# A change to a kernel

A Trainium2 kernel in raw Bass. Each change is traced through the code before it is run; then its result is given, and at the end why.

## The inputs

From the reference program:

~~~python
kernel_name = 'mk_conv_preact_d1_conv_nchw256_54c41c'
_drawn_inputs = setup_inputs
def setup_inputs(seed: int = 0):
    np.random.seed(seed)
    _w = jnp.asarray
    def _rec_inputs():
        import jax
        import jax.numpy as jnp
        _gk = jax.random.key(seed)
        x = -0.0003957 + 1 * jax.random.normal(jax.random.fold_in(_gk, 1), (64, 256, 28, 28), jnp.float32)
        return x
    x = _rec_inputs()
    def _L0_conv_setup():
        import jax, jax.numpy as jnp
        import numpy as np
        from jax import lax
        K = 8
        SCALE = 100.0
        @jax.custom_vjp
        def bin_w(x):
            return jnp.sign(x)
        def _bin_w_fwd(x):
            return (jnp.sign(x), None)
        def _bin_w_bwd(_, g):
            return (g,)
        bin_w.defvjp(_bin_w_fwd, _bin_w_bwd)
        @jax.custom_vjp
        def bin_a(x):
            return jnp.sign(x)
        def _bin_a_fwd(x):
            return (jnp.sign(x), x)
        def _bin_a_bwd(x, g):
            return (g * jnp.clip(2.0 - jnp.abs(2.0 * x), 0.0, None),)
        bin_a.defvjp(_bin_a_fwd, _bin_a_bwd)
        @jax.custom_vjp
        def sdp(m, z, rv):
            return (rv @ z)[0] + m
        def _sdp_fwd(m, z, rv):
            return ((rv @ z)[0] + m, rv)
        def _sdp_bwd(rv, g):
            grad_m = g
            grad_z = rv.T @ g[None, :] * np.sqrt(SCALE)
            return (grad_m, grad_z, jnp.zeros_like(rv))
        sdp.defvjp(_sdp_fwd, _sdp_bwd)
        def _forward(x, M, Z, alpha, rv):
            N = M.size
            m = M.reshape(N)
            z = Z.reshape(K, N)
            A = m * m + jnp.sum(z * z, axis=0) / SCALE
            inv = lax.rsqrt(A)
            m_used = m + lax.stop_gradient(m * inv - m)
            z_used = z + lax.stop_gradient(z * inv - z)
            w = sdp(m_used, z_used, rv)
            bw = bin_w(w).reshape(M.shape)
            ba = bin_a(x)
            out = lax.conv_general_dilated(ba, bw, window_strides=(1, 1), padding=((1, 1), (1, 1)), dimension_numbers=('NCHW', 'OIHW', 'NCHW'))
            return out * alpha
        key = jax.random.key(seed)
        k1, k2, k3, k4, k5 = jax.random.split(key, 5)
        x = jax.random.normal(k1, (64, 256, 28, 28), dtype=jnp.float32)
        M = jax.random.normal(k2, (256, 256, 3, 3), dtype=jnp.float32)
        Z = jax.random.normal(k3, (8, 256, 256, 3, 3), dtype=jnp.float32)
        alpha = jax.random.uniform(k4, (256, 1, 1), dtype=jnp.float32)
        rv = jax.random.normal(k5, (1, 8), dtype=jnp.float32) * np.float32(1.0 / np.sqrt(SCALE))
        return {'x': x, 'M': M, 'Z': Z, 'alpha': alpha, 'rv': rv}
    _L0_conv_all = _L0_conv_setup()
    _L0_conv_in = {k: v for k, v in _L0_conv_all.items() if k in ('M', 'Z', 'alpha', 'rv', )}
    del _L0_conv_all
    return {
        "x": x,
        "L0_conv_M": _L0_conv_in["M"],
        "L0_conv_Z": _L0_conv_in["Z"],
        "L0_conv_alpha": _L0_conv_in["alpha"],
        "L0_conv_rv": _L0_conv_in["rv"],
    }
def setup_inputs(seed=0):
    import zlib
    import numpy as np
    out = dict(_drawn_inputs(seed))
    spreads = {}
    factors = {}
    for name, (base, spread) in spreads.items():
        noise = np.random.default_rng([zlib.crc32(name.encode()), seed]).standard_normal(out[name].shape)
        drawn = base * np.exp(spread * noise) if base else spread * noise
        out[name] = jnp.asarray(drawn.astype(out[name].dtype))
    for name, factor in factors.items():
        out[name] = (out[name] * factor).astype(out[name].dtype)
    return out
~~~

## The kernel

This version passes the check below. Parts that the changes do not touch are left out, as marked.

~~~python
from contextlib import ExitStack
import concourse.bass as bass
from concourse import mybir
P = 128
ALU = mybir.AluOpType
ACT = mybir.ActivationFunctionType
BF16 = mybir.dt.bfloat16
F32 = mybir.dt.float32
F32R = mybir.dt.float32r
I32 = mybir.dt.int32
I16 = mybir.dt.int16
U16 = mybir.dt.uint16
GROUPS = 32
GN_EPS = 1e-5
# ... lines 15 to 28 stand in the diff
def conv_preact(nc, x, M, Z, alpha, rv, out):
    N, C, H, W = x.shape
# ... lines 31 to 41 stand in the diff
    CW = CB * TAPS
    UNITS = HALVES * CI // CB
    LOADS = UNITS // 2
    PARTS = P // CB
    GROUP_UNITS = UNITS // HALVES
    CPG = C // GROUPS
    INV_LAG = 2
    SIGN_LAG = 3
    BUILD_AT = GROUP_UNITS + SIGN_LAG
    TAP_ROUNDS = 3
    QUAD = 32
    KQ = P // QUAD
# ... lines 54 to 60 stand in the diff
    m_v = M.rearrange("o i a b -> o (i a b)")
    alpha_v = alpha.rearrange("(h p) a b -> h p (a b)", p=P)
    with ExitStack() as ctx:
        def sb(name, shape, dt):
            return ctx.enter_context(nc.sbuf_tensor(name, shape, dt))
        def psum(name, shape, dt):
# ... lines 67 to 85 stand in the diff
        one = sb("one", [P, P], F32)
        hundredth = sb("hundredth", [P, QUAD], F32)
        select = sb("select", [P, KQ, QUAD], F32)
# ... lines 89 to 108 stand in the diff
        stored = [sem(f"stored{i}") for i in range(SLOTS)]
        const_step = sem("const_step")
        borders_zero = sem("borders_zero")
        mix_step = sem("mix_step")
        z_squares_done = sem("z_squares_done")
        m_squares_done = sem("m_squares_done")
        q_done = sem("q_done")
# ... lines 116 to 122 left out
        act_sums_done = sem("act_sums_done")
        dve_sums_done = sem("dve_sums_done")
        bn_step = sem("bn_step")
        grp_done = sem("grp_done")
        grp_copied = sem("grp_copied")
        var_step = sem("var_step")
        var_done = sem("var_done")
        rstd_done = sem("rstd_done")
        shift_done = sem("shift_done")
        signs_done = sem("signs_done")
        first_done = sem("first_done")
        rest_done = sem("rest_done")
        part_done = sem("part_done")
        whole_done = sem("whole_done")
        low_done = sem("low_done")
        out_done = sem("out_done")
        def need(eng, s, value):
# ... lines 140 to 149 stand in the diff
            sp.dma_start(rv_sb[:], rv.to_broadcast([P, K])).then_inc(consts_loaded, 16)
            for h in range(HALVES):
                sp.dma_start(alpha_sb[:, h:h + 1], alpha_v[h]).then_inc(consts_loaded, 16)
            def load_weights(c):
                b, h = divmod(c, HALVES)
                need(sp, q_done, 2 * (c - ZR + 1))
                need(sp, z_squares_done, 2 * (c - ZR + 1))
                need(sp, m_squares_done, 2 * (c - ZR + 1))
                cols = slice(b * 2 * CW, (b + 1) * 2 * CW)
                for kq in range(K // KQ):
                    for j in range(KQ):
# ... lines 161 to 188 stand in the diff
                pe.wait_ge(z_loaded[c // 2 % ZR], Z_DMAS * (c // 2 // ZR + 1))
                need(pe, w_done, c - 2)
                cols = slice(c % 2 * CW, (c % 2 + 1) * CW)
                for kq in range(K // KQ):
                    for j in range(KQ):
                        pe.matmul(q_ps[c % 3][j * QUAD:(j + 1) * QUAD, 0:CW], mix[:, kq],
                                  z_sb[:, c // 2 % ZR, kq, j, cols], start=kq == 0, stop=False)
                for j in range(KQ):
                    mm = pe.matmul(q_ps[c % 3][j * QUAD:(j + 1) * QUAD, 0:CW], one[:, j * QUAD:(j + 1) * QUAD],
                                   m_sb[:, c // 2 % ZR, cols], start=False, stop=True)
                mm.then_inc(q_done, 1)
            def unit_a(c):
                pe.wait_ge(z_squares_done, c + 1)
                need(pe, inv_done, c - 1)
                for kq in range(K // KQ):
                    for j in range(KQ):
                        pe.matmul(a_ps[c % 2][j * QUAD:(j + 1) * QUAD, 0:CW], hundredth[:],
                                  z_sq[:, c % SQ, kq * KQ + j], start=kq == 0, stop=False)
                pe.wait_ge(m_squares_done, c + 1)
                for j in range(KQ):
                    mm = pe.matmul(a_ps[c % 2][j * QUAD:(j + 1) * QUAD, 0:CW], one[:, j * QUAD:(j + 1) * QUAD],
                                   m_sq[:, c % SQ], start=False, stop=True)
                mm.then_inc(a_done, 1)
            def pack_taps(ch):
                pe.wait_ge(w_sign_done, GROUP_UNITS * (ch + 1))
                v = [w_sign[:, ch, h].rearrange("p (i t) -> p t i", t=TAPS) for h in range(HALVES)]
                for g in range(TAP_ROUNDS):
                    n = ch * TAP_ROUNDS + g
                    if n >= 2:
                        pe.wait_ge(act_wts_done, n // 2)
                        need(pe, dve_wts_done, (n - 1) // 2)
                    for t in range(TAPS // TAP_ROUNDS):
                        tap = g * (TAPS // TAP_ROUNDS) + t
                        o = taps_ps[n % 2][:, t * P:(t + 1) * P]
                        pe.matmul(o, v[0][:, tap, :], ident[:, 0], start=t == 0, stop=False, skip_group_check=True)
# ... lines 224 to 251 stand in the diff
                unit_q(c)
                if c >= 1:
                    unit_a(c - 1)
# ... lines 255 to 276 stand in the diff
                act.wait_ge(z_loaded[c // 2 % ZR], Z_DMAS * (c // 2 // ZR + 1))
                need(act, a_done, c - SQ + 1)
                z = z_sb[:, c // 2 % ZR].rearrange("p q j f -> p (q j) f")[:, :, c % 2 * CW:(c % 2 + 1) * CW]
                nc.scalar.activation(z_sq[:, c % SQ], z, ACT.Square).then_inc(z_squares_done, 1)
            def unit_inv(c):
                act.wait_ge(a_done, c + 1)
                need(act, w_done, c - QR + 1)
                nc.scalar.activation(inv[:, c % QR], a_ps[c % 2][:, 0:CW],
                                     ACT.Abs_reciprocal_sqrt).then_inc(inv_done, 1)
            def unit_sign(c):
                act.wait_ge(w_done, c + 1)
                b, h = divmod(c // 2, HALVES)
                ch, slot = divmod(b * 2 + c % 2, PARTS)
                nc.scalar.activation(w_sign[:, ch, h, slot * CW:(slot + 1) * CW], w[:, c % QR],
                                     ACT.Sign).then_inc(w_sign_done, 1)
            def copy_taps(n):
                ch, g = divmod(n, TAP_ROUNDS)
                act.wait_ge(taps_done, n + 1)
# ... lines 295 to 329 stand in the diff
                    unit_inv(c - INV_LAG)
                if c >= SIGN_LAG:
                    unit_sign(c - SIGN_LAG)
# ... lines 333 to 369 stand in the diff
            def after(ins):
                made[0] += 1
                ins.then_inc(const_step, 1)
                pool.wait_ge(const_step, made[0])
            after(nc.gpsimd.memset(select[:], 0.0))
            for k in range(KQ):
                after(nc.gpsimd.affine_select(out=select[:, k], in_=select[:, k], compare_op=ALU.not_equal, fill=1.0,
                                              base=-k, pattern=[[-KQ, QUAD]], channel_multiplier=1))
# ... lines 378 to 381 left out
            after(nc.gpsimd.affine_select(out=hundredth[:], in_=hundredth[:], compare_op=ALU.is_ge, fill=0.0, base=0,
                                          pattern=[[-KQ, QUAD]], channel_multiplier=1))
            after(nc.gpsimd.affine_select(out=hundredth[:], in_=hundredth[:], compare_op=ALU.is_ge, fill=0.0,
                                          base=KQ - 1, pattern=[[KQ, QUAD]], channel_multiplier=-1))
            for k, value in enumerate((1.0, PACK + 1.0, -1.0)):
                after(nc.gpsimd.memset(ident[:, k], 0.0))
                after(nc.gpsimd.affine_select(out=ident[:, k], in_=ident[:, k], compare_op=ALU.not_equal, fill=value,
                                              base=0, pattern=[[-1, P]], channel_multiplier=1))
            v = average[:].rearrange("p (g c) -> p g c", c=CPG)
            after(nc.gpsimd.memset(average[:], 1.0 / CPG))
            after(nc.gpsimd.affine_select(out=v, in_=v, compare_op=ALU.is_ge, fill=0.0, base=0,
                                          pattern=[[-CPG, P // CPG], [0, CPG]], channel_multiplier=1))
# ... lines 394 to 413 stand in the diff
            dve.wait_ge(consts_loaded, 16 * (1 + HALVES))
            dve.wait_ge(const_step, 1 + KQ)
            for kq in range(K // KQ):
                nc.vector.tensor_scalar(mix[:, kq], select[:, 0], rv_sb[:, kq * KQ:kq * KQ + 1], None,
                                        ALU.mult).then_inc(mix_step, 1)
            for k in range(1, KQ):
                for kq in range(K // KQ):
                    dve.wait_ge(mix_step, (k - 1) * (K // KQ) + kq + 1)
                    nc.vector.scalar_tensor_tensor(out=mix[:, kq], in0=select[:, k],
                                                   scalar=rv_sb[:, kq * KQ + k:kq * KQ + k + 1], in1=mix[:, kq],
                                                   op0=ALU.mult, op1=ALU.add).then_inc(mix_step, 1)
            def unit_m_squares(c):
                dve.wait_ge(z_loaded[c // 2 % ZR], Z_DMAS * (c // 2 // ZR + 1))
                need(dve, a_done, c - SQ + 1)
                m = m_sb[:, c // 2 % ZR, c % 2 * CW:(c % 2 + 1) * CW]
                nc.vector.tensor_tensor(m_sq[:, c % SQ], m, m, ALU.mult).then_inc(m_squares_done, 1)
            def unit_w(c):
                dve.wait_ge(inv_done, c + 1)
                dve.wait_ge(q_done, c + 1)
                need(dve, w_sign_done, c - QR + 1)
                nc.vector.tensor_tensor(w[:, c % QR], q_ps[c % 3][:, 0:CW], inv[:, c % QR],
                                        ALU.mult).then_inc(w_done, 1)
            def copy_taps(n):
                ch, g = divmod(n, TAP_ROUNDS)
                dve.wait_ge(taps_done, n + 1)
# ... lines 439 to 498 stand in the diff
                    unit_w(c - INV_LAG)
# ... lines 500 to 545 stand in the diff
    import concourse.bacc as _bacc
    from concourse import mybir as _mybir
    from concourse.bass_utils import run_bass_kernel_spmd as _run
    nc = _bacc.Bacc("TRN2", target_bir_lowering=False, num_devices=1)
    arrays, args = {}, []
    for name in _INS:
# ... lines 552 to 558 left out
~~~

## The check

Each version is built for the chip and then run in the instruction-level simulator with its race detector on. The run must end, and the outputs must be finite and agree with the reference within bounds. A version can fail by a data race, a semaphore race, a deadlock, NaN or inf, wrong values, a read of memory that it has not written, or a refusal by the build. The simulator fills memory that was never written with NaN and refuses most reads of bytes that still belong to an earlier tile.

## Change 1, to the kernel above

~~~diff
--- before.py
+++ after.py
@@ -15,14 +15,12 @@
 Z_SCALE = 100.0
 PACK = 4095
 FRACTION = 65536.0
-SLOTS = 9
-LOAD_LEAD = 7
-STAT_LEAD = 3
-GROUP_LEAD = 2
-SIGN_LEAD = 1
-OUT_LAG = 2
-RING = 3
+TRI = 3
+BODY = 4
+TOP = 16
 SPLIT = 14
+STAT_LEAD = 2
+OWN_SLOTS = 4
 ZR = 3
 SQ = 2
 QR = 4
@@ -31,11 +29,17 @@
     K, CO, CI, KH, KW = Z.shape
     HALVES = C // P
     assert H == W and HALVES == 2 and CO == C and CI == C and KH == 3 and KW == 3
-    assert SLOTS % RING == 0 and N % SLOTS == 1 and N > 3 * SLOTS
+    TRIPLES = N // TRI
+    BODIES = TRIPLES // BODY
+    assert N % TRI == 1 and TRIPLES % BODY == 1 and BODIES > 3 and BODY % 2 == 0
     assert SPLIT * P < PACK / 2 and 9 * C - SPLIT * P < PACK / 2 and 9 * C * (PACK + 1) < 2 ** 24
     PIX = H * W
-    TR = H // 2
-    HALF_PIX = TR * W
+    HALF_PIX = PIX // 2
+    SIDE = (H - TOP) // 2
+    TILES = TRI + 2
+    TOP_PIX = TOP * W
+    SIDE_PIX = SIDE * W
+    SLOTS = TRI * BODY
     PH, PW = H + 2, W + 2
     TAPS = KH * KW
     CB = 32
@@ -54,7 +58,9 @@
     CONST_STEPS = 2 * 4 + 3 + 3 + 1 + KQ
     Z_DMAS = 16 * (K // KQ * KQ + 1)
     PRODUCTS = HALVES * TAPS
-    BODIES = N // SLOTS
+    EARLY = TRI * STAT_LEAD
+    Z_FLOATS = ZR * K * 2 * CW
+    X_FLOATS = max(SLOTS * HALVES * PIX, OWN_SLOTS * HALVES * PIX + Z_FLOATS)
     x_v = x.rearrange("n (h p) a b -> n p h (a b)", p=P)
     out_v = out.rearrange("n (h p) a b -> n p h (a b)", p=P)
     z_v = Z.rearrange("(q k) (h j o) i a b -> q h o k j (i a b)", k=KQ, j=KQ, o=QUAD)
@@ -67,19 +73,14 @@
             return ctx.enter_context(nc.psum_tensor(name, shape, dt))
         def sem(name):
             return ctx.enter_context(nc.semaphore(name))
-        x_sb = sb("x_sb", [P, SLOTS, HALVES, PIX], F32)
-        signs = sb("signs", [P, RING, HALVES, PH * PW], F32R)
+        x_flat = sb("x_sb", [P, X_FLOATS], F32)
+        signs = sb("signs", [P, 2 * TRI, HALVES, PH * PW], F32R)
         wts = sb("wts", [P, HALVES, TAPS, P], F32R)
-        z_sb = sb("z_sb", [P, ZR, K // KQ, KQ, 2 * CW], F32)
         m_sb = sb("m_sb", [P, ZR, 2 * CW], F32)
-        z_sq = sb("z_sq", [P, SQ, K, CW], F32)
         m_sq = sb("m_sq", [P, SQ, CW], F32)
-        inv = sb("inv", [P, QR, CW], F32)
-        w = sb("w", [P, QR, CW], F32)
-        w_sign = sb("w_sign", [P, HALVES, HALVES, PARTS * CW], BF16)
-        part = sb("part", [P, RING, PIX], I32)
-        whole = sb("whole", [P, PIX], I32)
-        low = sb("low", [P, PIX], F32)
+        part = sb("part", [P, TILES, 512], I32)
+        whole = sb("whole", [P, 2, TRI, PIX], I32)
+        low = sb("low", [P, 2, TRI, PIX], F32)
         rv_sb = sb("rv_sb", [P, K], F32)
         alpha_sb = sb("alpha_sb", [P, HALVES], F32)
         ident = sb("ident", [P, 3, P], BF16)
@@ -89,20 +90,30 @@
         mix = sb("mix", [P, K // KQ, QUAD], F32)
         average = sb("average", [P, P], F32)
         unread = sb("unread", [P, 2, PIX], BF16)
-        bn = sb("bn", [P, RING, 2, 6], F32)
-        chan = sb("chan", [P, RING, 4], F32)
-        grp = sb("grp", [P, RING, 4], F32)
-        mean_sq = sb("mean_sq", [P, RING, 2], F32)
-        var = sb("var", [P, RING, 2], F32)
-        var_eps = sb("var_eps", [P, RING, 2], F32)
-        rstd = sb("rstd", [P, RING, 2], F32)
-        shift = sb("shift", [P, RING, 2], F32)
-        conv_ps = [psum(f"conv_ps{i}", [P, 2, 512], F32) for i in range(RING)]
+        bn = sb("bn", [P, TRI, 4, 6], F32)
+        chan = sb("chan", [P, BODY, TRI, 4], F32)
+        grp = sb("grp", [P, BODY, TRI, 4], F32)
+        mean_sq = sb("mean_sq", [P, BODY, TRI, 2], F32)
+        var = sb("var", [P, BODY, TRI, 2], F32)
+        var_eps = sb("var_eps", [P, BODY, TRI, 2], F32)
+        rstd = sb("rstd", [P, BODY, TRI, 2], F32)
+        shift = sb("shift", [P, BODY, TRI, 2], F32)
+        x_sb = x_flat[:, 0:SLOTS * HALVES * PIX].rearrange("p (s h f) -> p s h f", h=HALVES, f=PIX)
+        z_sb = x_flat[:, OWN_SLOTS * HALVES * PIX:OWN_SLOTS * HALVES * PIX + Z_FLOATS].rearrange(
+            "p (r q j f) -> p r q j f", r=ZR, q=K // KQ, j=KQ)
+        z_sq = whole[:].bitcast(F32).rearrange("p r t f -> p (r t f)")[:, 0:SQ * K * CW].rearrange(
+            "p (r k f) -> p r k f", r=SQ, k=K)
+        low_flat = low[:].rearrange("p r t f -> p (r t f)")
+        inv = low_flat[:, 0:QR * CW].rearrange("p (r f) -> p r f", r=QR)
+        w = low_flat[:, QR * CW:2 * QR * CW].rearrange("p (r f) -> p r f", r=QR)
+        w_sign = low_flat[:, 2 * QR * CW:2 * QR * CW + HALVES * PARTS * CW].bitcast(BF16).rearrange(
+            "p (c h f) -> p c h f", c=HALVES, h=HALVES)
+        conv_ps = [psum(f"conv_ps{i}", [P, 512], F32) for i in range(TILES)]
         grp_ps = psum("grp_ps", [P, 512], F32)
-        wt_ps = psum("wt_ps", [P, 512], F32)
-        q_ps = [conv_ps[0][:, 0], conv_ps[0][:, 1], conv_ps[1][:, 0]]
-        a_ps = [conv_ps[1][:, 1], conv_ps[2][:, 0]]
-        taps_ps = [wt_ps[:], conv_ps[2][:, 1]]
+        wt_ps = [psum(f"wt_ps{i}", [P, 512], F32) for i in range(2)]
+        q_ps = conv_ps[0:3]
+        a_ps = conv_ps[3:5]
+        taps_ps = wt_ps
         consts_loaded = sem("consts_loaded")
         z_loaded = [sem(f"z_loaded{i}") for i in range(ZR)]
         x_loaded = [sem(f"x_loaded{i}") for i in range(SLOTS)]
@@ -140,10 +151,28 @@
             if not (isinstance(value, int) and value <= 0):
                 eng.wait_ge(s, value)
         def bodies(eng, body):
-            body(0, SLOTS, True, False)
+            body(0, BODY, True, False)
             with eng.Fori(1, BODIES - 1, 1) as r:
-                body(r, SLOTS, False, False)
-            body(BODIES - 1, SLOTS + N % SLOTS, False, True)
+                body(r, BODY, False, False)
+            body(BODIES - 1, BODY + 1, False, True)
+        def width(t, last):
+            return 1 if last and t == BODY + 1 else 0 if last and t > BODY + 1 else TRI
+        def slot_of(t, j):
+            return (TRI * t + j) % SLOTS
+        def laps(t, j):
+            return (TRI * t + j) // SLOTS
+        def columns(b):
+            return TOP_PIX if b < TRI else TRI * SIDE_PIX if b < TILES else 2 * SIDE_PIX
+        def bank(b):
+            return b if b < TILES else 1
+        def flat_tile(v, b):
+            return v if b < TRI or b == TILES else v.rearrange("p (j f) -> p j f", j=TRI)
+        def image_tile(v, b):
+            if b < TRI:
+                return v[:, b, 0:TOP_PIX]
+            if b == TILES:
+                return v[:, 0, TOP_PIX:PIX]
+            return v[:, :, TOP_PIX + (b - TRI) * SIDE_PIX:TOP_PIX + (b - TRI + 1) * SIDE_PIX]
         block = ctx.enter_context(nc.Block())
         @block.sync
         def _(sp):
@@ -161,28 +190,35 @@
                         sp.dma_start(z_sb[:, c % ZR, kq, j],
                                      z_v[kq, h, :, :, j, cols]).then_inc(z_loaded[c % ZR], 16)
                 sp.dma_start(m_sb[:, c % ZR], m_v[h * P:(h + 1) * P, cols]).then_inc(z_loaded[c % ZR], 16)
-            def load(r, s, first):
-                lap, slot = divmod(s, SLOTS)
-                if not (first and lap == 0):
-                    sp.wait_ge(stored[slot], (r + lap) * 16)
-                sp.dma_start(x_sb[:, slot], x_v[r * SLOTS + s]).then_inc(x_loaded[slot], 16)
-            def store(r, s):
-                sp.wait_ge(out_done, (r * SLOTS + s + 1) * HALVES)
-                sp.dma_start(out_v[r * SLOTS + s], x_sb[:, s % SLOTS]).then_inc(stored[s % SLOTS], 16)
+            def load(r, t, j, first):
+                if not (first and laps(t, j) == 0):
+                    sp.wait_ge(stored[slot_of(t, j)], (r + laps(t, j)) * 16)
+                sp.dma_start(x_sb[:, slot_of(t, j)], x_v[r * SLOTS + TRI * t + j]).then_inc(x_loaded[slot_of(t, j)], 16)
+            def store(r, t, j):
+                sp.wait_ge(out_done, (r * SLOTS + TRI * t + j + 1) * HALVES)
+                sp.dma_start(out_v[r * SLOTS + TRI * t + j], x_sb[:, slot_of(t, j)]).then_inc(stored[slot_of(t, j)], 16)
             for c in range(LOADS):
                 load_weights(c)
                 if c == LOADS - 4:
-                    load(0, 0, True)
-            for s in range(1, LOAD_LEAD):
-                load(0, s, True)
+                    load(0, 0, 0, True)
+            for i in range(1, SLOTS):
+                if i == OWN_SLOTS:
+                    sp.wait_ge(q_done, UNITS)
+                    sp.wait_ge(z_squares_done, UNITS)
+                load(0, i // TRI, i % TRI, True)
             def body(r, count, first, last):
-                for s in range(count):
-                    store(r, s)
-                    if s + LOAD_LEAD < count or not last:
-                        load(r, s + LOAD_LEAD, first)
+                for t in range(count):
+                    store(r, t, 0)
+                    store(r, t, 1)
+                    if width(t + BODY, last) > 0:
+                        load(r, t + BODY, 0, first)
+                    store(r, t, 2)
+                    for j in range(1, width(t + BODY, last)):
+                        load(r, t + BODY, j, first)
             bodies(sp, body)
-            for s in range(SLOTS):
-                sp.wait_ge(stored[s], 16 * (BODIES + (1 if s < N % SLOTS else 0)))
+            store(BODIES - 1, BODY + 1, 0)
+            for n in range(SLOTS):
+                sp.wait_ge(stored[n], 16 * len(range(n, N, SLOTS)))
         @block.tensor
         def _(pe):
             def unit_q(c):
@@ -224,28 +260,35 @@
                         pe.matmul(o, v[1][:, tap, :], ident[:, 1], start=False, stop=False, skip_group_check=True)
                         mm = pe.matmul(o, v[1][:, tap, :], ident[:, 2], start=False, stop=True, skip_group_check=True)
                     mm.then_inc(taps_done, 1)
-            def group(i, s):
-                pe.wait_ge(act_sums_done, 2 * (i + 1))
-                pe.wait_ge(dve_sums_done, i + 1)
-                need(pe, grp_copied, i)
-                pe.matmul(grp_ps[:, 0:4], average[:], chan[:, s % RING], start=True, stop=True).then_inc(grp_done, 1)
-            def products(s, n0, n1):
+            def group(g, t, j0, j1, images):
+                need(pe, act_sums_done, (images - EARLY) * 2)
+                pe.wait_ge(dve_sums_done, images)
+                need(pe, grp_copied, g)
+                pe.matmul(grp_ps[:, 0:4 * (j1 - j0)], average[:],
+                          chan[:, t % BODY, j0:j1].rearrange("p j k -> p (j k)"), start=True,
+                          stop=True).then_inc(grp_done, 1)
+            def products(t, b, n0, n1):
                 for n in range(n0, n1):
                     ch, tap = divmod(n, TAPS)
                     kh, kw = divmod(tap, KW)
-                    v = signs[:, s % RING, ch].rearrange("p (a b) -> p a b", b=PW)
-                    for t in range(2):
-                        mm = pe.matmul(conv_ps[s % RING][:, t, 0:HALF_PIX], wts[:, ch, tap],
-                                       v[:, t * TR + kh:(t + 1) * TR + kh, kw:kw + W], start=n == 0,
-                                       stop=n == PRODUCTS - 1, skip_group_check=True)
+                    v = signs[:, t % 2 * TRI:(t % 2 + 1) * TRI, ch].rearrange("p j (a b) -> p j a b", b=PW)
+                    if b < TRI:
+                        e = v[:, b, kh:kh + TOP, kw:kw + W]
+                    elif b == TILES:
+                        e = v[:, 0, TOP + kh:H + kh, kw:kw + W]
+                    else:
+                        row = TOP + (b - TRI) * SIDE + kh
+                        e = v[:, :, row:row + SIDE, kw:kw + W]
+                    mm = pe.matmul(conv_ps[bank(b)][:, 0:columns(b)], wts[:, ch, tap], e, start=n == 0,
+                                   stop=n == PRODUCTS - 1, skip_group_check=True)
                 return mm
-            def first_products(i, s):
-                pe.wait_ge(signs_done, (i + 1) * HALVES)
-                need(pe, low_done, i - RING + 1)
-                products(s, 0, SPLIT).then_inc(first_done, 1)
-            def rest_products(i, s):
-                pe.wait_ge(part_done, i + 1)
-                products(s, SPLIT, PRODUCTS).then_inc(rest_done, 1)
+            def first_products(k, t, b, signed, number):
+                pe.wait_ge(signs_done, (k * TRI + signed) * HALVES)
+                need(pe, low_done, number - TILES + 1)
+                products(t, b, 0, SPLIT).then_inc(first_done, 1)
+            def rest_products(t, b, number):
+                pe.wait_ge(part_done, number + 1)
+                products(t, b, SPLIT, PRODUCTS).then_inc(rest_done, 1)
             pe.wait_ge(const_step, CONST_STEPS)
             pe.wait_ge(mix_step, K)
             for c in range(UNITS):
@@ -255,22 +298,29 @@
                 if c == BUILD_AT:
                     pack_taps(0)
                 if c == UNITS - 4:
-                    group(0, 0)
+                    group(0, 0, 0, 1, 1)
             unit_a(UNITS - 1)
             pack_taps(1)
-            group(1, 1)
+            group(1, 0, 1, TRI, TRI)
             pe.wait_ge(act_wts_done, HALVES * TAP_ROUNDS // 2)
             pe.wait_ge(dve_wts_done, HALVES * TAP_ROUNDS // 2)
             def body(r, count, first, last):
-                for s in range(count):
-                    i = r * SLOTS + s
-                    first_products(i, s)
-                    if s + GROUP_LEAD < count or not last:
-                        group(i + GROUP_LEAD, s + GROUP_LEAD)
-                    if not (first and s == 0):
-                        rest_products(i - 1, s - 1)
+                for t in range(count):
+                    k = r * BODY + t
+                    for b in range(TILES):
+                        number = k * TILES + b
+                        first_products(k, t, b, min(b + 1, TRI), number)
+                        if b == (3 if first and t == 0 else 0) and width(t + 1, last) > 0:
+                            group(k + 2, t + 1, 0, width(t + 1, last), k * TRI + TRI + width(t + 1, last))
+                        if not (first and t == 0 and b == 0):
+                            rest_products(t if b > 0 else t - 1, b - 1 if b > 0 else TILES - 1, number - 1)
             bodies(pe, body)
-            rest_products(N - 1, SLOTS + N % SLOTS - 1)
+            number = TRIPLES * TILES
+            first_products(TRIPLES, BODY + 1, 0, 1, number)
+            rest_products(BODY, TILES - 1, number - 1)
+            first_products(TRIPLES, BODY + 1, TILES, 1, number + 1)
+            rest_products(BODY + 1, 0, number)
+            rest_products(BODY + 1, TILES, number + 1)
         @block.scalar
         def _(act):
             def unit_squares(c):
@@ -295,35 +345,35 @@
                 nt = TAPS // TAP_ROUNDS
                 nc.scalar.activation(wts[:, ch, g * nt:(g + 1) * nt].rearrange("p t o -> p (t o)"),
                                      taps_ps[n % 2][:, 0:nt * P], ACT.Copy).then_inc(act_wts_done, 1)
-            def sums(r, s):
-                lap, slot = divmod(s, SLOTS)
-                act.wait_ge(x_loaded[slot], (r + lap + 1) * 16)
-                need(act, act_sums_done, (r * SLOTS + s) * 2)
-                nc.scalar.activation(unread[:, 0], x_sb[:, slot, 0], ACT.Copy, scale=1.0 / PIX,
-                                     accum_out=chan[:, s % RING, 0:1]).then_inc(act_sums_done, 1)
-                nc.scalar.activation(unread[:, 1], x_sb[:, slot, 0], ACT.Square, scale=1.0 / W,
-                                     accum_out=chan[:, s % RING, 1:2]).then_inc(act_sums_done, 1)
-            def copy_group(i, s):
-                act.wait_ge(grp_done, i + 1)
-                nc.scalar.activation(grp[:, s % RING], grp_ps[:, 0:4], ACT.Copy).then_inc(grp_copied, 1)
-            def deviation(i, s):
-                act.wait_ge(var_done, i + 1)
-                nc.scalar.activation(rstd[:, s % RING], var_eps[:, s % RING],
+            def sums(r, t, j):
+                act.wait_ge(x_loaded[slot_of(t, j)], (r + laps(t, j) + 1) * 16)
+                need(act, act_sums_done, (r * SLOTS + TRI * t + j - EARLY) * 2)
+                x0 = x_sb[:, slot_of(t, j), 0]
+                nc.scalar.activation(unread[:, 0], x0, ACT.Copy, scale=1.0 / PIX,
+                                     accum_out=chan[:, t % BODY, j, 0:1]).then_inc(act_sums_done, 1)
+                nc.scalar.activation(unread[:, 1], x0, ACT.Square, scale=1.0 / W,
+                                     accum_out=chan[:, t % BODY, j, 1:2]).then_inc(act_sums_done, 1)
+            def copy_group(g, t, j0, j1):
+                act.wait_ge(grp_done, g + 1)
+                nc.scalar.activation(grp[:, t % BODY, j0:j1].rearrange("p j k -> p (j k)"),
+                                     grp_ps[:, 0:4 * (j1 - j0)], ACT.Copy).then_inc(grp_copied, 1)
+            def deviation(g, t, j0, j1):
+                act.wait_ge(var_done, g + 1)
+                nc.scalar.activation(rstd[:, t % BODY, j0:j1], var_eps[:, t % BODY, j0:j1],
                                      ACT.Abs_reciprocal_sqrt).then_inc(rstd_done, 1)
-            def image_signs(i, s):
-                act.wait_ge(shift_done, i + 1)
-                need(act, rest_done, i - RING + 1)
+            def image_signs(k, g, t, j):
+                act.wait_ge(shift_done, g + 1)
+                need(act, rest_done, (k - 1) * TILES)
                 for h in range(HALVES):
-                    o = signs[:, s % RING, h].rearrange("p (a b) -> p a b", b=PW)[:, 1:H + 1, 1:W + 1]
-                    nc.scalar.activation(o, x_sb[:, s % SLOTS, h].rearrange("p (a b) -> p a b", b=W), ACT.Sign,
-                                         bias=shift[:, s % RING, h:h + 1],
-                                         scale=rstd[:, s % RING, h:h + 1]).then_inc(signs_done, 1)
-            def fraction(i, s):
-                act.wait_ge(first_done, i + 1)
-                need(act, whole_done, i - RING + 1)
-                nc.scalar.activation(part[:, s % RING].rearrange("p (t f) -> p t f", t=2),
-                                     conv_ps[s % RING][:, :, 0:HALF_PIX], ACT.Copy, scale=-FRACTION / PACK,
-                                     bias=FRACTION / 2).then_inc(part_done, 1)
+                    o = signs[:, t % 2 * TRI + j, h].rearrange("p (a b) -> p a b", b=PW)[:, 1:H + 1, 1:W + 1]
+                    nc.scalar.activation(o, x_sb[:, slot_of(t, j), h].rearrange("p (a b) -> p a b", b=W), ACT.Sign,
+                                         bias=shift[:, t % BODY, j, h:h + 1],
+                                         scale=rstd[:, t % BODY, j, h:h + 1]).then_inc(signs_done, 1)
+            def fraction(b, number):
+                act.wait_ge(first_done, number + 1)
+                need(act, whole_done, number - TILES + 1)
+                nc.scalar.activation(part[:, bank(b), 0:columns(b)], conv_ps[bank(b)][:, 0:columns(b)], ACT.Copy,
+                                     scale=-FRACTION / PACK, bias=FRACTION / 2).then_inc(part_done, 1)
             for c in range(UNITS):
                 unit_squares(c)
                 if c >= INV_LAG:
@@ -333,37 +383,47 @@
                 if c == BUILD_AT:
                     copy_taps(0)
                     copy_taps(2)
-                if c == UNITS - 5:
-                    sums(0, 0)
                 if c == UNITS - 3:
-                    copy_group(0, 0)
+                    copy_group(0, 0, 0, 1)
                 if c == UNITS - 2:
-                    deviation(0, 0)
+                    deviation(0, 0, 0, 1)
                     act.wait_ge(borders_zero, 1)
-                    image_signs(0, 0)
+                    image_signs(0, 0, 0, 0)
             unit_inv(UNITS - 2)
             unit_sign(UNITS - 3)
             unit_inv(UNITS - 1)
             unit_sign(UNITS - 2)
             unit_sign(UNITS - 1)
-            sums(0, 1)
             copy_taps(4)
-            copy_group(1, 1)
-            deviation(1, 1)
-            sums(0, 2)
+            copy_group(1, 0, 1, TRI)
+            deviation(1, 0, 1, TRI)
+            image_signs(0, 1, 0, 1)
             def body(r, count, first, last):
-                for s in range(count):
-                    i = r * SLOTS + s
-                    if s + SIGN_LEAD < count or not last:
-                        image_signs(i + SIGN_LEAD, s + SIGN_LEAD)
-                    if s + GROUP_LEAD < count or not last:
-                        copy_group(i + GROUP_LEAD, s + GROUP_LEAD)
-                    if s + STAT_LEAD < count or not last:
-                        sums(r, s + STAT_LEAD)
-                    if s + GROUP_LEAD < count or not last:
-                        deviation(i + GROUP_LEAD, s + GROUP_LEAD)
-                    fraction(i, s)
+                for t in range(count):
+                    k = r * BODY + t
+                    start = first and t == 0
+                    later, then = width(t + STAT_LEAD, last), width(t + 1, last)
+                    for b in range(TILES):
+                        if start and b == 0:
+                            fraction(0, 0)
+                            image_signs(0, 1, 0, 2)
+                            continue
+                        j = b - 1 if start else b
+                        if j < later:
+                            sums(r, t + STAT_LEAD, j)
+                        fraction(b, k * TILES + b)
+                        if b == (3 if start else 0):
+                            copy_group(k + 2, t + 1, 0, then)
+                        if b == (4 if start else 1):
+                            deviation(k + 2, t + 1, 0, then)
+                        if not start and 2 <= b < 2 + then:
+                            image_signs(k + 1, k + 2, t + 1, b - 2)
+                    if start:
+                        for j in range(TRI):
+                            image_signs(k + 1, k + 2, t + 1, j)
             bodies(act, body)
+            fraction(0, TRIPLES * TILES)
+            fraction(TILES, TRIPLES * TILES + 1)
         @block.gpsimd
         def _(pool):
             made = [0]
@@ -394,20 +454,20 @@
             after(nc.gpsimd.affine_select(out=v, in_=v, compare_op=ALU.is_ge, fill=0.0, base=CPG - 1,
                                           pattern=[[CPG, P // CPG], [0, CPG]], channel_multiplier=-1))
             nc.gpsimd.memset(signs[:].bitcast(F32), 0.0).then_inc(borders_zero, 1)
-            def variance(i, s):
-                pool.wait_ge(grp_copied, i + 1)
-                k = s % RING
-                n = i * 2
-                mean = grp[:, k, 0:4:2]
-                nc.gpsimd.tensor_tensor(mean_sq[:, k], mean, mean, ALU.mult).then_inc(var_step, 1)
-                pool.wait_ge(var_step, n + 1)
-                nc.gpsimd.tensor_tensor(var[:, k], grp[:, k, 1:4:2], mean_sq[:, k], ALU.subtract).then_inc(var_step, 1)
-            for s in range(GROUP_LEAD):
-                variance(s, s)
+            def variance(g, t, j0, j1):
+                pool.wait_ge(grp_copied, g + 1)
+                v = slice(j0, j1)
+                mean = grp[:, t % BODY, v, 0:4:2]
+                nc.gpsimd.tensor_tensor(mean_sq[:, t % BODY, v], mean, mean, ALU.mult).then_inc(var_step, 1)
+                pool.wait_ge(var_step, g * 2 + 1)
+                nc.gpsimd.tensor_tensor(var[:, t % BODY, v], grp[:, t % BODY, v, 1:4:2], mean_sq[:, t % BODY, v],
+                                        ALU.subtract).then_inc(var_step, 1)
+            variance(0, 0, 0, 1)
+            variance(1, 0, 1, TRI)
             def body(r, count, first, last):
-                for s in range(count):
-                    if s + GROUP_LEAD < count or not last:
-                        variance(r * SLOTS + s + GROUP_LEAD, s + GROUP_LEAD)
+                for t in range(count):
+                    if width(t + 1, last) > 0:
+                        variance(r * BODY + t + 2, t + 1, 0, width(t + 1, last))
             bodies(pool, body)
         @block.vector
         def _(dve):
@@ -439,60 +499,73 @@
                 nt = TAPS // TAP_ROUNDS
                 nc.vector.tensor_copy(wts[:, ch, g * nt:(g + 1) * nt].rearrange("p t o -> p (t o)"),
                                       taps_ps[n % 2][:, 0:nt * P]).then_inc(dve_wts_done, 1)
-            def sums(r, s, first_output=None, second_output=None, third_output=None):
-                lap, slot = divmod(s, SLOTS)
-                dve.wait_ge(x_loaded[slot], (r + lap + 1) * 16)
-                k = s % RING
-                n = (r * SLOTS + s) * 3
-                nc.vector.bn_stats(bn[:, k, 0], x_sb[:, slot, 1, 0:HALF_PIX]).then_inc(bn_step, 1)
-                if first_output:
-                    first_output()
-                nc.vector.bn_stats(bn[:, k, 1], x_sb[:, slot, 1, HALF_PIX:PIX]).then_inc(bn_step, 1)
+            def sums_of_both(i):
+                t, j = divmod(i, TRI)
+                dve.wait_ge(x_loaded[i], 16)
+                v, c = bn[:, j], chan[:, t, j]
+                for h in range(HALVES):
+                    for a in range(2):
+                        nc.vector.bn_stats(v[:, 2 * h + a],
+                                           x_sb[:, i, h, a * HALF_PIX:(a + 1) * HALF_PIX]).then_inc(bn_step, 1)
+                dve.wait_ge(bn_step, i * 6 + 4)
+                for h in range(HALVES):
+                    nc.vector.bn_aggr(c[:, 2 * h:2 * h + 2],
+                                      v[:, 2 * h:2 * h + 2].rearrange("p c k -> p (c k)")).then_inc(bn_step, 1)
+                dve.wait_ge(bn_step, i * 6 + 6)
+                for h in range(HALVES):
+                    ins = nc.vector.scalar_tensor_tensor(out=c[:, 2 * h + 1:2 * h + 2], in0=c[:, 2 * h:2 * h + 1],
+                                                         scalar=c[:, 2 * h:2 * h + 1], in1=c[:, 2 * h + 1:2 * h + 2],
+                                                         op0=ALU.mult, op1=ALU.add)
+                ins.then_inc(dve_sums_done, 1)
+            def sums(r, t, j, between):
+                dve.wait_ge(x_loaded[slot_of(t, j)], (r + laps(t, j) + 1) * 16)
+                c = chan[:, t % BODY, j]
+                n = EARLY * 6 + (r * SLOTS + TRI * t + j - EARLY) * 3
+                for a in range(2):
+                    nc.vector.bn_stats(bn[:, j, a], x_sb[:, slot_of(t, j), 1, a * HALF_PIX:(a + 1) * HALF_PIX]
+                                       ).then_inc(bn_step, 1)
                 dve.wait_ge(bn_step, n + 2)
-                if second_output:
-                    second_output()
-                nc.vector.bn_aggr(chan[:, k, 2:4], bn[:, k].rearrange("p c k -> p (c k)")).then_inc(bn_step, 1)
-                if third_output:
-                    third_output()
+                between()
+                nc.vector.bn_aggr(c[:, 2:4], bn[:, j, 0:2].rearrange("p c k -> p (c k)")).then_inc(bn_step, 1)
                 dve.wait_ge(bn_step, n + 3)
-                nc.vector.scalar_tensor_tensor(out=chan[:, k, 3:4], in0=chan[:, k, 2:3],
-                                               scalar=chan[:, k, 2:3], in1=chan[:, k, 3:4],
+                nc.vector.scalar_tensor_tensor(out=c[:, 3:4], in0=c[:, 2:3], scalar=c[:, 2:3], in1=c[:, 3:4],
                                                op0=ALU.mult, op1=ALU.add).then_inc(dve_sums_done, 1)
-            def bounded(i, s):
-                dve.wait_ge(var_step, (i + 1) * 2)
-                nc.vector.tensor_scalar(var_eps[:, s % RING], var[:, s % RING], 0.0, GN_EPS, ALU.max,
+            def bounded(g, t, j0, j1):
+                dve.wait_ge(var_step, (g + 1) * 2)
+                nc.vector.tensor_scalar(var_eps[:, t % BODY, j0:j1], var[:, t % BODY, j0:j1], 0.0, GN_EPS, ALU.max,
                                         ALU.add).then_inc(var_done, 1)
-            def negative_mean(i, s):
-                dve.wait_ge(rstd_done, i + 1)
-                k = s % RING
-                nc.vector.scalar_tensor_tensor(out=shift[:, k], in0=grp[:, k, 0:4:2], scalar=-1.0,
-                                               in1=rstd[:, k], op0=ALU.mult, op1=ALU.mult).then_inc(shift_done, 1)
-            def pixels(v):
-                return v.rearrange("p (t f) -> p t f", t=2)
-            def high_sum(i, s):
-                dve.wait_ge(rest_done, i + 1)
-                dve.wait_ge(part_done, i + 1)
-                need(dve, out_done, i * HALVES)
-                fractions = part[:, s % RING].bitcast(U16)[:, 0:2 * PIX:2]
-                nc.vector.scalar_tensor_tensor(out=pixels(whole[:]), in0=conv_ps[s % RING][:, :, 0:HALF_PIX],
-                                               scalar=FRACTION / PACK, in1=pixels(fractions), op0=ALU.mult,
+            def negative_mean(g, t, j0, j1):
+                dve.wait_ge(rstd_done, g + 1)
+                nc.vector.scalar_tensor_tensor(out=shift[:, t % BODY, j0:j1], in0=grp[:, t % BODY, j0:j1, 0:4:2],
+                                               scalar=-1.0, in1=rstd[:, t % BODY, j0:j1], op0=ALU.mult,
+                                               op1=ALU.mult).then_inc(shift_done, 1)
+            def high(v):
+                return v.bitcast(I16)[..., 1::2]
+            def high_sum(k, t, b, number):
+                dve.wait_ge(rest_done, number + 1)
+                need(dve, out_done, (k - 1) * TRI * HALVES)
+                fractions = part[:, bank(b), 0:columns(b)].bitcast(U16)[:, 0::2]
+                nc.vector.scalar_tensor_tensor(out=image_tile(whole[:, t % 2], b),
+                                               in0=flat_tile(conv_ps[bank(b)][:, 0:columns(b)], b),
+                                               scalar=FRACTION / PACK, in1=flat_tile(fractions, b), op0=ALU.mult,
                                                op1=ALU.add).then_inc(whole_done, 1)
-            def high(t):
-                return t[:].bitcast(I16)[:, 1:2 * PIX:2]
-            def low_sum(i, s):
-                dve.wait_ge(whole_done, i + 1)
-                nc.vector.scalar_tensor_tensor(out=pixels(low[:]), in0=pixels(high(whole)), scalar=-float(PACK),
-                                               in1=conv_ps[s % RING][:, :, 0:HALF_PIX], op0=ALU.mult,
+            def low_sum(k, t, b, number):
+                dve.wait_ge(whole_done, number + 1)
+                nc.vector.scalar_tensor_tensor(out=image_tile(low[:, t % 2], b),
+                                               in0=image_tile(high(whole[:, t % 2]), b), scalar=-float(PACK),
+                                               in1=flat_tile(conv_ps[bank(b)][:, 0:columns(b)], b), op0=ALU.mult,
                                                op1=ALU.add).then_inc(low_done, 1)
-            def high_output(i, s):
-                nc.vector.scalar_tensor_tensor(out=x_sb[:, s % SLOTS, 1], in0=high(whole), scalar=alpha_sb[:, 1:2],
-                                               in1=x_sb[:, s % SLOTS, 1], op0=ALU.mult,
-                                               op1=ALU.add).then_inc(out_done, 1)
-            def low_output(i, s):
-                dve.wait_ge(low_done, i + 1)
-                nc.vector.scalar_tensor_tensor(out=x_sb[:, s % SLOTS, 0], in0=low[:], scalar=alpha_sb[:, 0:1],
-                                               in1=x_sb[:, s % SLOTS, 0], op0=ALU.mult,
-                                               op1=ALU.add).then_inc(out_done, 1)
+            def tile_sums(k, t, b, number, between=None):
+                high_sum(k, t, b, number)
+                if between:
+                    between()
+                low_sum(k, t, b, number)
+            def outputs(t, j, tiles):
+                dve.wait_ge(low_done, tiles)
+                for h, v in ((1, high(whole[:, t % 2, j])), (0, low[:, t % 2, j])):
+                    o = x_sb[:, slot_of(t, j), h]
+                    nc.vector.scalar_tensor_tensor(out=o, in0=v, scalar=alpha_sb[:, h:h + 1], in1=o, op0=ALU.mult,
+                                                   op1=ALU.add).then_inc(out_done, 1)
             for c in range(UNITS):
                 unit_m_squares(c)
                 if c >= INV_LAG:
@@ -500,46 +573,53 @@
                 if c == BUILD_AT:
                     copy_taps(1)
                 if c == UNITS - 5:
-                    sums(0, 0)
+                    sums_of_both(0)
                 if c == UNITS - 2:
-                    bounded(0, 0)
-                    negative_mean(0, 0)
+                    bounded(0, 0, 0, 1)
+                    negative_mean(0, 0, 0, 1)
             unit_w(UNITS - 2)
+            sums_of_both(1)
             unit_w(UNITS - 1)
-            sums(0, 1)
+            sums_of_both(2)
             copy_taps(3)
             copy_taps(5)
-            bounded(1, 1)
-            negative_mean(1, 1)
-            sums(0, 2)
+            bounded(1, 0, 1, TRI)
+            negative_mean(1, 0, 1, TRI)
+            for i in range(TRI, EARLY):
+                sums_of_both(i)
             def body(r, count, first, last):
-                for s in range(count):
-                    i = r * SLOTS + s
-                    before = (i - OUT_LAG, s - OUT_LAG)
-                    ready = not (first and s < OUT_LAG)
-                    if ready:
-                        high_sum(*before)
-                    if s + GROUP_LEAD < count or not last:
-                        bounded(i + GROUP_LEAD, s + GROUP_LEAD)
-                    if s + STAT_LEAD < count or not last:
-                        if ready:
-                            sums(r, s + STAT_LEAD, lambda: low_sum(*before), lambda: high_output(*before),
-                                 lambda: low_output(*before))
-                        else:
-                            sums(r, s + STAT_LEAD)
-                    elif ready:
-                        low_sum(*before)
-                        high_output(*before)
-                        low_output(*before)
-                    if s + GROUP_LEAD < count or not last:
-                        negative_mean(i + GROUP_LEAD, s + GROUP_LEAD)
+                for t in range(count):
+                    k = r * BODY + t
+                    start = first and t == 0
+                    later, then = width(t + STAT_LEAD, last), width(t + 1, last)
+                    end = k * TILES
+                    for b in range(TILES):
+                        if b >= 2 and b - 2 < later and b > 2:
+                            sums(r, t + STAT_LEAD, b - 2, lambda: tile_sums(k, t, b - 2, end + b - 2))
+                        elif b >= 2:
+                            tile_sums(k, t, b - 2, end + b - 2)
+                        elif not start and b == 0 and later > 0:
+                            sums(r, t + STAT_LEAD, 0, lambda: tile_sums(k - 1, t - 1, TRI, end - 2))
+                        elif not start:
+                            tile_sums(k - 1, t - 1, b + TRI, end + b - 2)
+                        if not start and 1 <= b < 1 + TRI:
+                            outputs(t - 1, b - 1, end)
+                        if b == (3 if start else 1):
+                            bounded(k + 2, t + 1, 0, then)
+                        if b == (4 if start else 2):
+                            negative_mean(k + 2, t + 1, 0, then)
+                        if start and b == 2:
+                            sums(r, t + STAT_LEAD, 0, lambda: None)
             bodies(dve, body)
-            for s in range(OUT_LAG, 0, -1):
-                i, k = N - s, SLOTS + N % SLOTS - s
-                high_sum(i, k)
-                low_sum(i, k)
-                high_output(i, k)
-                low_output(i, k)
+            end = TRIPLES * TILES
+            for b in (TRI, TRI + 1):
+                tile_sums(TRIPLES - 1, BODY, b, end - TILES + b)
+            outputs(BODY, 0, end)
+            tile_sums(TRIPLES, BODY + 1, 0, end)
+            outputs(BODY, 1, end)
+            tile_sums(TRIPLES, BODY + 1, TILES, end + 1)
+            outputs(BODY, 2, end)
+            outputs(BODY + 1, 0, end + 2)
 _INS = ['x', 'L0_conv_M', 'L0_conv_Z', 'L0_conv_alpha', 'L0_conv_rv']
 def kernel(**inputs):
     import numpy as _np
~~~

### Trace

1. Hunks in order.
- Constants: TRI=3, BODY=4, TOP=16, STAT_LEAD=2, OWN_SLOTS=4. With N=64: TRIPLES=21, BODIES=5, SLOTS=12, TILES=5, SIDE=6, TOP_PIX=448, SIDE_PIX=168, EARLY=6.
- Buffers: `x_flat` holds `x_sb` and `z_sb`; `whole` holds `z_sq`; `low` holds `inv`, `w`, `w_sign`. PSUM becomes five conv banks, `grp_ps` and two `wt_ps`.
- Helpers: `width`, `slot_of`, `laps`, `columns`, `bank`, `image_tile`.
- SP: loads and stores by triple. PE: groups per triple, tiles of at most 504 columns. ACT: sums from image 6, `fraction` per tile. Pool: `variance` per triple. DVE: `sums_of_both` for images 0-5, tile sums, outputs per image, tail.

2. Space. `x_flat` is max(18816, 6272+13824)=20096 floats, 80384 B. `signs` 43200, `wts` 9216, `m_sb` 6912, `m_sq` 2304, `part` 10240, `whole` and `low` 18816 each, the rest about 7 KB. The total is near 197000 B, below about 208 KiB. PSUM is 5+1+2=8 banks, exactly all of them. The aliases fit: `z_sq` needs 2*8*288=4608 floats of 4704; `inv`, `w` and `w_sign` need 1152+1152+2304=4608 of 4704.

3. Do image loads hit live weights? `z_sb` starts at float 6272, which is where slot 4 starts. Slots 0-3 lie below. At `i == OWN_SLOTS` SP waits `q_done` and `z_squares_done` at UNITS=16; PE and ACT are the only `z_sb` readers (`unit_q`, `unit_squares`). `unit_m_squares` reads `m_sb`, its own buffer. Disjoint in time.

4. Does the first write to `whole` or `low` hit setup data? `high_sum` waits `rest_done` 1. PE reached that matmul after all `unit_a` (the `z_sq` reader) and after `pack_taps(1)`, which waits `w_sign_done` 16, hence ACT's reads of `w`. The conv banks were `q_ps` and `a_ps`: PE waits `dve_wts_done` 3 and `act_wts_done` 3; `copy_taps(5)` follows `unit_w(15)` and `copy_taps(4)` follows `unit_inv(15)`. Those waits order the reuse.

5. Setup liveness. `sums_of_both(0)` at DVE c=11 needs only `x_loaded[0]`, issued after `load_weights(4)`. PE at c=12 runs `group(0)` on `dve_sums_done` 1; ACT copies at c=13; at c=14 ACT's `unit_inv(12)` precedes `deviation(0)`, so DVE's `unit_w(12)` and `bounded(0)` can run. `group(1)` needs 3 images, supplied before `copy_taps(3)`. No cycle.

6. `sums_of_both` counts: four `bn_stats` and two `bn_aggr` give `bn_step` 6 per image, waits `i * 6 + 4` and `+ 6`; later images start at EARLY*6=36 with 3 each, matching `n`. Only the second of the two in-place `scalar_tensor_tensor` increments `dve_sums_done`. Does PE see the h=0 result? The Trainium skill's PSUM page gives VectorE a strict FIFO queue, and its vector page says the next op starts after the pipe drains, while warning that a same-engine read needs a semaphore. Here the reader is PE, behind the later op's completion, so FIFO order covers the earlier write. `bn[:, j]` is rewritten only after its aggregate was waited for.

7. First triple. PE b=0: `signs_done` 2; b=1: 4, then `rest_products` of tile 0 on `part_done` 1; b=2: 6; b=3: group 2 with images=6, so the `act_sums_done` need is 0 and `dve_sums_done` is 6. ACT: `fraction(0,0)`, signs of image 2, then `sums` of images 6-8 around fractions 1-3, `copy_group(2)` at b=3, `deviation(2)` at b=4. DVE: tile 0 at b=2, tile 1 and `bounded(2)` at b=3, tile 2 and `negative_mean(2)` at b=4. Tile 2 needs `rest_done` 3, issued in PE b=3. It progresses.

8. Middle triple, k=1: PE tile 5 needs `signs_done` 8, `low_done` 1; group 3 wants `act_sums_done` 6, `dve_sums_done` 9, all from triple 0's trip. DVE b=0 and b=1 do tiles 3 and 4; `outputs(0, 0, 5)` waits `low_done` 5. ACT `deviation(3)` needs `bounded(3)` at DVE b=1, whose tile 4 needs `rest_done` 5 from PE b=0. ACT signs for triple 2 at b=2 need `negative_mean(3)`, after tile 5, whose rest is in PE b=1. PE tile 9 needs `low_done` 5. Each wait points to something issued earlier.

9. Rings. `signs` t%2: ACT waits `rest_done` (k-1)*5, all of triple k-2. `part`: `whole_done` number-4 frees the tile five back. Conv banks: `low_done` number-4 likewise. DVE no longer waits `part_done` in `high_sum`; PE's `rest_products` waits `part_done` number+1 before `rest_done`, closing it. `whole`/`low` t%2: `out_done` (k-1)*6. `chan`, `grp`, `rstd`, `shift` have four slots, and ACT's `shift_done` waits and DVE's `rstd_done` waits bring earlier readers in before reuse. BODY is even, so local t keeps parity with k.

10. Bank conflicts: each tile has one bank. ACT reads it between `first_done` and `part_done`, DVE after `rest_done`; PE re-enters after `low_done`. `grp_ps` is guarded by `grp_copied`. No pairing is left open.

11. Last body r=4: `width(5)`=1. SP loads image 63 at t=1 into slot 15%12=3 after `stored[3]` 80, five stores counted. Its sums run at t=3; `x_loaded[3]` 96 equals six loads. Group 22 at t=4 wants `act_sums_done` (64-6)*2=116, and 58 images give 116. ACT then has `then`=1, so one `image_signs`. DVE t=4 has later=0 and takes `tile_sums` of tile b+3.

12. Tail: tile 105 uses bank 0 with `low_done` 101 (tile 100); tile 106 uses bank 1 with 102 (tile 101). Signs want 128=64*2. DVE does 103, 104, 105, 106, then `outputs(BODY + 1, 0, end + 2)` on `low_done` 107. `store` image 63 waits `out_done` 128. The final `stored` counts are range lengths. All agree.

13. Operands. Side tiles stream [P,3,6,28], 504 columns, within the 512 limit; the last is 12*28=336. Row starts 16, 22 and kh up to 2 end at 30=PH. The output is flat with equal count. `image_tile` writes [P,3,168] at stride 784. `scalar_tensor_tensor` has at most one PSUM input, and its SBUF inputs start at partition 0. Pool touches SBUF only. `high` uses `[..., 1::2]`, an ellipsis on an access pattern; printed lines show no refusal of it.

14. Values: early statistics by `bn_aggr` give mean and var+mean², the same as ACT's 1/784 scaled sums. The split stays 14 of 18 products.

15. Weighing: no fault was found. The riskiest access is x loading over `z_sb`, closed by `sp.wait_ge(q_done, UNITS)` with `z_squares_done`; the single increment in `sums_of_both` and the ellipsis leave small doubt. The forecast is a pass.

Verdict before the run: it passes the check (chance of passing: 85 in 100).

### Result

The version passed the check. It also gave the right result on a Trainium2 chip.

## Why change 1 passed

A near version deadlocked:

~~~text
DeadlockException: Deadlock detected!
simulate(): machine quiescent with 60 timeline(s) still parked — deadlock:
  core 0 I-1067: parked on SemWait { wait: SyncWait { sync_type: semaphore, id: 153, ant_name: Some("part_done"), wait_mode: sem_ge_imm, wait_value: Some(2), wait_reg: None }, receive_overhead_ns: 29 }
  core 0 I-1085: parked on Device
~~~

From that version to this one:

~~~diff
--- before.py
+++ after.py
@@ -409,6 +409,7 @@
                             image_signs(0, 1, 0, 2)
                             continue
-                        if b < later:
-                            sums(r, t + STAT_LEAD, b)
+                        j = b - 1 if start else b
+                        if j < later:
+                            sums(r, t + STAT_LEAD, j)
                         fraction(b, k * TILES + b)
                         if b == (3 if start else 0):
@@ -416,6 +417,4 @@
                         if b == (4 if start else 1):
                             deviation(k + 2, t + 1, 0, then)
-                        if start and b == 2:
-                            sums(r, t + STAT_LEAD, 0)
                         if not start and 2 <= b < 2 + then:
                             image_signs(k + 1, k + 2, t + 1, b - 2)
~~~

The easiest place to break was ACT's order in the first triple. Before its activations `sums` has `need(act, act_sums_done, (r * SLOTS + TRI * t + j - EARLY) * 2)`. ACT alone increments that semaphore, so image 6 needs 0, image 7 needs 2 and image 8 needs 4, and they must be issued in that order.

The trip at b=0 ends in `continue`, so `j = b - 1 if start else b` gives images 6, 7 and 8 at b=1, 2 and 3, each before its `fraction`.

The near version took `if b < later:` with b as the image. At b=1 it asked for image 7, which waits for 2 while the count is 0. The increments would come from image 6's `sums`, placed later in the same stream under `if start and b == 2:`. ACT therefore waits on itself and never reaches the fraction of tile 1, so `part_done` stays at 1.

The message shows a wait for `part_done` 2. That is likely PE's `rest_products` of tile 1, `pe.wait_ge(part_done, number + 1)`, a consequence of ACT's stop. The message does not name ACT's own wait.

The deciding rule comes from the code: a wait cannot be met by increments that stand behind it in the same engine's stream.

The trace in hindsight. Step 7 decided it: it lists ACT's first trip correctly, "then `sums` of images 6-8 around fractions 1-3". It did not work out the `act_sums_done` needs 0, 2 and 4 inside those calls, which is where the near version stopped; step 15 called the `z_sb` reuse the riskiest access instead. The pass settles, for this version, that the build takes `[..., 1::2]` and that the simulator accepts the single increment in `sums_of_both`; the chip run also gave the right result.

To carry over. When a software-pipelined loop skips a first trip, recompute the index of each call that waits on its own engine's counter, and check that the calls are still issued in counter order.
